# A change to a kernel

A Trainium2 kernel in Tile for eight cores. Each change is traced through the code before it is run; then its result is given, and at the end why.

## The inputs

From the reference program:

~~~python
kernel_name = 'mk_conv_preact_d2_conv_nhwc16_8150a6'
_drawn_inputs = setup_float32
def setup_float32(seed: int = 0):
    np.random.seed(seed)
    _w = jnp.asarray
    def _rec_inputs():
        import jax
        import jax.numpy as jnp
        _gk = jax.random.key(0)
        x = -7.109e-05 + 0.9999 * jax.random.normal(jax.random.fold_in(_gk, 1), (64, 256, 256, 16), jnp.float32)
        return x
    x = _rec_inputs()
    def _L0_conv_setup():
        import jax, jax.numpy as jnp
        import numpy as np
        from jax import lax
        N, H, W, C = (64, 256, 256, 16)
        O, K = (16, 3)
        key = jax.random.key(0)
        k_in, k_u, k_v, k_w = jax.random.split(key, 4)
        u = jax.random.normal(k_u, (O, K), dtype=jnp.float32) * np.sqrt(2.0 / (O + K)).astype(np.float32)
        v = jax.random.normal(k_v, (O, K), dtype=jnp.float32) * np.sqrt(2.0 / (O + K)).astype(np.float32)
        w = jax.random.normal(k_w, (O, C), dtype=jnp.float32) * np.sqrt(2.0 / (O + C)).astype(np.float32)
        b = jnp.zeros((O,), dtype=jnp.float32)
        inputs = jax.random.normal(k_in, (N, H, W, C), dtype=jnp.float32)
        return {'inputs': inputs, 'u': u, 'v': v, 'w': w, 'b': b}
    _L0_conv_all = _L0_conv_setup()
    _L0_conv_in = {k: v for k, v in _L0_conv_all.items() if k in ('u', 'v', 'w', 'b', )}
    del _L0_conv_all
    def _L1_conv_setup():
        import jax, jax.numpy as jnp
        import numpy as np
        from jax import lax
        N, H, W, C = (64, 256, 256, 16)
        O, K = (16, 3)
        key = jax.random.key(0)
        k_in, k_u, k_v, k_w = jax.random.split(key, 4)
        u = jax.random.normal(k_u, (O, K), dtype=jnp.float32) * np.sqrt(2.0 / (O + K)).astype(np.float32)
        v = jax.random.normal(k_v, (O, K), dtype=jnp.float32) * np.sqrt(2.0 / (O + K)).astype(np.float32)
        w = jax.random.normal(k_w, (O, C), dtype=jnp.float32) * np.sqrt(2.0 / (O + C)).astype(np.float32)
        b = jnp.zeros((O,), dtype=jnp.float32)
        inputs = jax.random.normal(k_in, (N, H, W, C), dtype=jnp.float32)
        return {'inputs': inputs, 'u': u, 'v': v, 'w': w, 'b': b}
    _L1_conv_all = _L1_conv_setup()
    _L1_conv_in = {k: v for k, v in _L1_conv_all.items() if k in ('u', 'v', 'w', 'b', )}
    del _L1_conv_all
    return {
        "x": x,
        "L0_conv_u": _L0_conv_in["u"],
        "L0_conv_v": _L0_conv_in["v"],
        "L0_conv_w": _L0_conv_in["w"],
        "L0_conv_b": _L0_conv_in["b"],
        "L1_conv_u": _L1_conv_in["u"],
        "L1_conv_v": _L1_conv_in["v"],
        "L1_conv_w": _L1_conv_in["w"],
        "L1_conv_b": _L1_conv_in["b"],
    }
def setup_float32(seed=0):
    import zlib
    import numpy as np
    out = dict(_drawn_inputs(seed))
    spreads = {'L0_conv_b': (0.0, 0.1), 'L1_conv_b': (0.0, 0.1)}
    factors = {}
    for name, (base, spread) in spreads.items():
        noise = np.random.default_rng([zlib.crc32(name.encode()), seed]).standard_normal(out[name].shape)
        drawn = base * np.exp(spread * noise) if base else spread * noise
        out[name] = jnp.asarray(drawn.astype(out[name].dtype))
    for name, factor in factors.items():
        out[name] = (out[name] * factor).astype(out[name].dtype)
    return out
def setup_inputs():
    return {k: jnp.asarray(v).astype(jnp.bfloat16) for k, v in setup_float32(0).items()}
~~~

## The kernel

This version passes the check below.

~~~python
from contextlib import ExitStack
import numpy as np
from concourse import mybir, bass
from concourse.libnrt import PhysicalAddress, get_dma_mask_from_physical, logical_to_physical_core_id
F32 = mybir.dt.float32
BF = mybir.dt.bfloat16
ALU = mybir.AluOpType
ACTF = mybir.ActivationFunctionType
POOL = mybir.EngineType.Pool
PERIODS = 9
def input_shard_spec():
    return {}
def _tables():
    p = np.arange(128)
    r, wi, c = p // 64, (p // 16) % 4, p % 16
    mc = (c[:, None] == np.arange(16)[None]).astype(np.float32)
    wo = np.arange(6) - 1
    mu = np.zeros((128, 3, 6), np.float32)
    for j in range(3):
        mu[:, j, :] = (wi[:, None] - wo[None] + 1) == j
    mv = np.zeros((128, 3, 3), np.float32)
    for i in range(3):
        for ro in range(2):
            mv[:, i, ro] = (r - ro + 1) == i
        mv[:, i, 2] = np.where(r == 0, i == 2, i == 0)
    mg = np.zeros((128, 2, 32), np.float32)
    for g in range(8):
        mg[:, :, g * 4 : g * 4 + 4] = ((c // 2) == g)[:, None, None]
    ident = np.eye(128, dtype=np.float32)
    return np.concatenate([a.reshape(128, -1) for a in (mc, mu, mv, mg, ident)], axis=1)
def kernel(tc, ins, outs):
    nc = tc.nc
    x, out = ins["x"], outs[0]
    ov = out[:].rearrange("n (p r) w c -> n p r (w c)", r=2)
    pid = nc.sync.partition_id()
    tab = _tables()
    tabd = nc.inline_tensor(tab, name="tables")
    groups = [list(range(8))]
    def image(k, r):
        if k < 4:
            return 8 * k + r
        if k < 8:
            return 31 + 7 * (k - 4) + r if r else None
        return {1: 61, 2: 62, 3: 63, 4: 60}.get(r)
    def image_index(k):
        if k < 4:
            return pid + 8 * k
        if k < 8:
            return pid + (31 + 7 * (k - 4))
        return (pid & 3) + 60
    with (
        tc.sbuf_pool(name="const", bufs=1) as const,
        tc.sbuf_pool(name="xp", bufs=1) as xp,
        tc.sbuf_pool(name="op", bufs=4) as op,
        tc.sbuf_pool(name="sm", bufs=2) as sm,
        tc.psum_pool(name="ptp", bufs=2) as ptp,
        tc.psum_pool(name="pcv", bufs=3) as pcv,
        ExitStack() as late,
    ):
        setup_pool = tc.sbuf_pool(name="setup", bufs=1)
        su = setup_pool.__enter__()
        nc.scalar.preload_act_table(ACTF.Sqrt)
        X = {}
        XB = [xp.tile([128, 2, 4096], BF, name=f"x{i}") for i in range(4)]
        def load(k, parts):
            X[k] = XB[k % 4]
            src = x[bass.ds(image_index(k), 1)].rearrange("n (p r) w c -> (n p) r (w c)", r=2)
            def go():
                n = 4096 // parts
                for h in range(parts):
                    nc.sync.dma_start(out=X[k][:, :, h * n : (h + 1) * n], in_=src[:, :, h * n : (h + 1) * n])
            if k < 4:
                go()
            else:
                with tc.If(pid > 0):
                    go()
        load(0, 4)
        T = su.tile([128, tab.shape[1]], F32, name="T")
        nc.scalar.dma_start(out=T[:], in_=tabd[:])
        us = su.tile([128, 2, 16, 3], BF, name="us")
        vs = su.tile([128, 2, 16, 3], BF, name="vs")
        ws = su.tile([128, 2, 16, 16], BF, name="ws")
        bs = su.tile([128, 2, 16], BF, name="bs")
        for L in range(2):
            for t, nm in ((us, "u"), (vs, "v"), (ws, "w")):
                src = ins[f"L{L}_conv_{nm}"][:, :].flatten().rearrange("(o f) -> o f", o=1)
                nc.scalar.dma_start(out=t[:, L].rearrange("p a b -> p (a b)"), in_=src.broadcast_to([128, src.shape[1]]))
            src = ins[f"L{L}_conv_b"][:].rearrange("(o f) -> o f", o=1)
            nc.scalar.dma_start(out=bs[:, L], in_=src.broadcast_to([128, 16]))
        for k in range(1, 4):
            load(k, 2)
        o = 0
        mc = T[:, o : o + 16]
        o += 16
        mu = T[:, o : o + 18].rearrange("p (j w) -> p j w", j=3)
        o += 18
        mv = T[:, o : o + 9].rearrange("p (i r) -> p i r", i=3)
        o += 9
        mgt = const.tile([128, 2, 32], F32, name="mgt")
        mg = mgt[:]
        nc.gpsimd.tensor_copy(out=mg, in_=T[:, o : o + 64].rearrange("p (s g) -> p s g", s=2))
        o += 64
        ident = const.tile([128, 128], BF, name="ident")
        nc.gpsimd.tensor_copy(out=ident[:], in_=T[:, o : o + 128])
        ones = const.tile([128, 128], BF, name="ones")
        nc.gpsimd.memset(ones[:], 1.0 / 128)
        onesf = const.tile([128, 128], F32, name="onesf")
        nc.gpsimd.memset(onesf[:], 1.0 / 512)
        epst = const.tile([128, 1], F32, name="epst")
        nc.gpsimd.memset(epst[:], 1e-5)
        sts = [const.tile([128, 2, 8, 4], F32, name=f"st{i}") for i in range(2)]
        for t in sts:
            nc.gpsimd.memset(t[:], 0.0)
        junk = const.tile([128, 2, 128, 2], BF, name="junk")
        XTs = [const.tile([128, 64, 132], BF, name=f"xt{i}") for i in range(2)]
        for xt in XTs:
            nc.gpsimd.memset(xt[:, :, 1:2], 0.0)
            nc.gpsimd.memset(xt[:, :, 130:131], 0.0)
        Ws, brow = [], []
        for L in range(2):
            wm = su.tile([128, 16, 16], F32, name="wm")
            nc.gpsimd.tensor_tensor(out=wm[:], in0=ws[:, L], in1=mc.unsqueeze(1).broadcast_to([128, 16, 16]), op=ALU.mult)
            A = su.tile([128, 16], F32, name="A")
            nc.vector.tensor_reduce(out=A[:], in_=wm[:], op=ALU.add, axis=mybir.AxisListType.X)
            U = su.tile([128, 6, 16], F32, name="U")
            V = su.tile([128, 3, 16], F32, name="V")
            for dst, m, src, n in ((U, mu, us, 6), (V, mv, vs, 3)):
                for j in range(3):
                    a = m[:, j, :].unsqueeze(2).broadcast_to([128, n, 16])
                    b = src[:, L, :, j].unsqueeze(1).broadcast_to([128, n, 16])
                    if j == 0:
                        nc.gpsimd.tensor_tensor(out=dst[:], in0=a, in1=b, op=ALU.mult)
                    else:
                        t = su.tile([128, 6, 16], F32, name="tmpw")
                        nc.gpsimd.tensor_tensor(out=t[:, :n], in0=a, in1=b, op=ALU.mult)
                        nc.gpsimd.tensor_tensor(out=dst[:], in0=dst[:], in1=t[:, :n], op=ALU.add)
            nc.gpsimd.tensor_tensor(out=V[:], in0=V[:], in1=A[:].unsqueeze(1).broadcast_to([128, 3, 16]), op=ALU.mult)
            W = const.tile([128, 3, 6, 16], BF, name=f"W{L}")
            for rr in range(3):
                nc.gpsimd.tensor_tensor(out=W[:, rr], in0=U[:], in1=V[:, rr].unsqueeze(1).broadcast_to([128, 6, 16]), op=ALU.mult)
            br = const.tile([128, 32, 16], BF, name=f"br{L}")
            nc.gpsimd.tensor_copy(out=br[:], in_=bs[:, L].unsqueeze(1).broadcast_to([128, 32, 16]))
            Ws.append(W)
            brow.append(br)
        setup_pool.__exit__(None, None, None)
        slp = late.enter_context(tc.sbuf_pool(name="sl", bufs=3, reuse_waits="tile"))
        NACT = 4
        def stat_ops(bn, st, xt, half, nact):
            v = xt[:].rearrange("p r (w c) -> p r w c", c=16)
            def one(g):
                src = v[:, :, half * 128 : (half + 1) * 128, 2 * g : 2 * g + 2]
                if g < 8 - nact:
                    nc.vector.bn_stats(out=bn[:, g, half, :], in_=src)
                else:
                    nc.scalar.activation(out=junk[:], in_=src, func=ACTF.Identity, scale=1.0 / 256, accum_out=st[:, 0, g, half : half + 1])
                    nc.scalar.activation(out=junk[:], in_=src, func=ACTF.Square, scale=1.0 / 16, accum_out=st[:, 1, g, half : half + 1])
            order = [g for p in zip(range(8 - nact), range(8 - nact, 8)) for g in p] if nact == 4 else list(range(8))
            return [lambda g=g: one(g) for g in order]
        def finish_stats(bn, st, nact):
            n = 8 - nact
            t = bn[:, :n].rearrange("p g h (e s) -> p (g h e) s", s=3)
            s0 = st[:, 0, :n].rearrange("p g k -> p (g k)")
            s1 = st[:, 1, :n].rearrange("p g k -> p (g k)")
            nc.vector.tensor_copy(out=s0, in_=t[:, :, 1])
            sq = sm.tile([128, 32], F32, name="sq")
            nc.vector.tensor_tensor(out=sq[:, : 4 * n], in0=t[:, :, 1], in1=t[:, :, 1], op=ALU.mult)
            nc.vector.scalar_tensor_tensor(out=s1, in0=t[:, :, 2], scalar=1.0 / 256, in1=sq[:, : 4 * n], op0=ALU.mult, op1=ALU.add)
            ps = ptp.tile([128, 2, 32], F32, name="pstat", tag="tp")
            nc.tensor.matmul(ps[:].rearrange("p a b -> p (a b)"), lhsT=onesf[:], rhs=st[:].rearrange("p a g b -> p (a g b)"), start=True, stop=True)
            pr = sm.tile([128, 2, 32], F32, name="pr")
            nc.vector.tensor_tensor(out=pr[:], in0=ps[:], in1=mg, op=ALU.mult)
            me = sm.tile([128, 2], F32, name="me")
            nc.vector.tensor_reduce(out=me[:], in_=pr[:], op=ALU.add, axis=mybir.AxisListType.X)
            var = sm.tile([128, 1], F32, name="var")
            nc.vector.scalar_tensor_tensor(out=var[:], in0=me[:, 0:1], scalar=me[:, 0:1], in1=me[:, 1:2], op0=ALU.mult, op1=ALU.subtract)
            nc.vector.tensor_scalar(out=var[:], in0=var[:], scalar1=-1.0, scalar2=0.0, op0=ALU.mult, op1=ALU.max)
            sd = sm.tile([128, 1], F32, name="sd")
            nc.scalar.activation(out=sd[:], in_=var[:], func=ACTF.Sqrt, bias=epst[:])
            rs = sm.tile([128, 1], F32, name="rs")
            nc.vector.reciprocal(out=rs[:], in_=sd[:])
            nb = sm.tile([128, 1], F32, name="nb")
            nc.vector.scalar_tensor_tensor(out=nb[:], in0=me[:, 0:1], scalar=-1.0, in1=rs[:], op0=ALU.mult, op1=ALU.mult)
            return rs, nb
        def transposes(i, xt, XT, rs, nb):
            tp = ptp.tile([128, 8, 128], BF, name="tp")
            for b in range(8):
                for r in range(2):
                    nc.tensor.transpose(out=tp[64 * r : 64 * r + 64, b], in_=xt[:, r, (8 * i + b) * 64 : (8 * i + b + 1) * 64], identity=ident[:])
            nc.scalar.activation(out=XT[:, 8 * i : 8 * i + 8, 2:130], in_=tp[:], func=ACTF.Identity, scale=rs[:], bias=nb[:])
        def conv(L, g, XT):
            ps = pcv.tile([128, 2, 512], F32, name="cps")
            W = Ws[L]
            for ro in range(2):
                nc.tensor.matmul(ps[:, ro], lhsT=ones[:], rhs=brow[L][:].rearrange("p a b -> p (a b)"), start=True, stop=False, skip_group_check=True)
            jobs = []
            for bi in range(-1, 9):
                b = 8 * g + bi
                if not 0 <= b < 64:
                    continue
                a, z = max(-1, -4 * bi), min(4, 31 - 4 * bi)
                jobs.append((b, (4 * bi + a) * 16, (4 * bi + z + 1) * 16, a + 1, z + 2))
            for b, c0, c1, a, z in jobs:
                for ro in range(2):
                    nc.tensor.matmul(ps[:, ro, c0:c1], lhsT=XT[:, b, 2:130], rhs=W[:, ro, a:z].rearrange("p a b -> p (a b)"), start=False, stop=False, skip_group_check=True)
            for n, (b, c0, c1, a, z) in enumerate(jobs):
                last = n == len(jobs) - 1
                nc.tensor.matmul(ps[:, 0, c0:c1], lhsT=XT[64:128, b, 1:129], rhs=W[64:128, 2, a:z].rearrange("p a b -> p (a b)"), start=False, stop=last, skip_group_check=True)
                nc.tensor.matmul(ps[:, 1, c0:c1], lhsT=XT[0:64, b, 3:131], rhs=W[0:64, 2, a:z].rearrange("p a b -> p (a b)"), start=False, stop=last, skip_group_check=True)
            return ps
        def gather(k, q, oc):
            senders = [r for r in range(1, 8) if image(k, r) is not None]
            slot = slp.tile([128, 7, 2, 1024], BF, name="slot")
            with tc.collective(replica_groups=groups, sems=1, shared_outs=[slot[:]], alternate_barrier_sems=True) as cc:
                for arm in tc.SwitchCoreId([POOL]):
                    rank = arm.logical % 8
                    base = arm.logical - rank
                    phys = [logical_to_physical_core_id(base + r, arm.node_id_4, trn_type="TRN2") for r in range(8)]
                    me = arm.pa.phys
                    if rank in senders:
                        pa = PhysicalAddress.from_phys(phys[0], node_id=arm.node_id_4)
                        cc.remote_dma(
                            slot[:, rank - 1],
                            oc[:],
                            remote_sem=cc.sems[0],
                            pid=pa.pnc,
                            routing_id=pa.rid,
                            dma_engine_mask=get_dma_mask_from_physical(me, phys[0]),
                        )
                    else:
                        cc.wait_entry_barrier(synchronizes=[slot[:]])
                        if rank == 0:
                            tot = sum(bin(get_dma_mask_from_physical(phys[r], me)).count("1") for r in senders)
                            cc.wait_inc(cc.sems[0], tot, acquire=[slot[:]])
            with tc.If(pid == 0):
                if image(k, 0) is not None:
                    nc.sync.dma_start(out=ov[image(k, 0), :, :, q * 1024 : (q + 1) * 1024], in_=oc[:])
                for r in senders:
                    nc.sync.dma_start(out=ov[image(k, r), :, :, q * 1024 : (q + 1) * 1024], in_=slot[:, r - 1])
        BN = {}
        def bnt(key):
            BN[key] = sm.tile([128, 8, 2, 6], F32, name=f"bn{key[1]}")
            return BN[key]
        def layer(L, k):
            XT = XTs[L]
            nact = NACT if L == 0 else 0
            norm = {}
            oc = {}
            def first():
                norm["s"] = finish_stats(BN.pop((k, L)), sts[L], nact)
                if L == 0:
                    bnt((k, 1))
                transposes(0, X[k], XT, *norm["s"])
            def step(g):
                if g < 7:
                    transposes(g + 1, X[k], XT, *norm["s"])
                ps = conv(L, g, XT)
                sl = slice(g * 512, (g + 1) * 512)
                if L == 0:
                    nc.vector.scalar_tensor_tensor(out=X[k][:, :, sl], in0=ps[:], scalar=0.0, in1=X[k][:, :, sl], op0=ALU.max, op1=ALU.add)
                    if g in (3, 7):
                        for f in stat_ops(BN[k, 1], sts[1], X[k], g // 4, 0):
                            f()
                else:
                    if g % 2 == 0:
                        oc["t"] = op.tile([128, 2, 1024], BF, name="oc")
                    o = oc["t"]
                    nc.vector.scalar_tensor_tensor(out=o[:, :, (g % 2) * 512 : (g % 2 + 1) * 512], in0=ps[:], scalar=0.0, in1=X[k][:, :, sl], op0=ALU.max, op1=ALU.add)
                    if g % 2 == 1:
                        gather(k, g // 2, o)
            return [first] + [lambda g=g: step(g) for g in range(8)]
        def stats0(k):
            bnt((k, 0))
            return stat_ops(BN[k, 0], sts[0], X[k], 0, NACT) + stat_ops(BN[k, 0], sts[0], X[k], 1, NACT)
        for f in stats0(0):
            f()
        for f in layer(0, 0):
            f()
        for f in stats0(1):
            f()
        for k in range(PERIODS):
            if 1 <= k and k + 3 < PERIODS:
                load(k + 3, 2)
            b = layer(1, k)
            a = layer(0, k + 1) if k + 1 < PERIODS else []
            s0 = stats0(k + 2) if k + 2 < PERIODS else []
            for i in range(max(len(a), len(b) + 1)):
                if i < len(a):
                    a[i]()
                if 1 <= i <= len(b):
                    b[i - 1]()
                for f in s0[2 * i : 2 * i + 2]:
                    f()
~~~

## The check

Each version is built for the chip and then run in the instruction-level simulator with its race detector on. The run must end, and the outputs must be finite and agree with the reference within bounds. A version can fail by a data race, a semaphore race, a deadlock, NaN or inf, wrong values, a read of memory that it has not written, or a refusal by the build. The simulator fills memory that was never written with NaN and refuses most reads of bytes that still belong to an earlier tile. Tile gives a tile its slot at its first write; tiles of one tag take their slots in the order in which the code first writes them, while other ready work may be reordered; a deadlock over slots is found when the kernel is built.

## Change 1, to the kernel above

~~~diff
--- before.py
+++ after.py
@@ -23,9 +23,9 @@
         for ro in range(2):
             mv[:, i, ro] = (r - ro + 1) == i
         mv[:, i, 2] = np.where(r == 0, i == 2, i == 0)
-    mg = np.zeros((128, 2, 32), np.float32)
+    mg = np.zeros((128, 2, 64), np.float32)
     for g in range(8):
-        mg[:, :, g * 4 : g * 4 + 4] = ((c // 2) == g)[:, None, None]
+        mg[:, :, g * 8 : g * 8 + 8] = ((c // 2) == g)[:, None, None]
     ident = np.eye(128, dtype=np.float32)
     return np.concatenate([a.reshape(128, -1) for a in (mc, mu, mv, mg, ident)], axis=1)
 def kernel(tc, ins, outs):
@@ -96,21 +96,18 @@
         o += 18
         mv = T[:, o : o + 9].rearrange("p (i r) -> p i r", i=3)
         o += 9
-        mgt = const.tile([128, 2, 32], F32, name="mgt")
+        mgt = const.tile([128, 2, 64], F32, name="mgt")
         mg = mgt[:]
-        nc.gpsimd.tensor_copy(out=mg, in_=T[:, o : o + 64].rearrange("p (s g) -> p s g", s=2))
-        o += 64
+        nc.gpsimd.tensor_copy(out=mg, in_=T[:, o : o + 128].rearrange("p (s g) -> p s g", s=2))
+        o += 128
         ident = const.tile([128, 128], BF, name="ident")
         nc.gpsimd.tensor_copy(out=ident[:], in_=T[:, o : o + 128])
         ones = const.tile([128, 128], BF, name="ones")
-        nc.gpsimd.memset(ones[:], 1.0 / 128)
+        nc.gpsimd.memset(ones[:], 1.0 / 64)
         onesf = const.tile([128, 128], F32, name="onesf")
         nc.gpsimd.memset(onesf[:], 1.0 / 512)
         epst = const.tile([128, 1], F32, name="epst")
         nc.gpsimd.memset(epst[:], 1e-5)
-        sts = [const.tile([128, 2, 8, 4], F32, name=f"st{i}") for i in range(2)]
-        for t in sts:
-            nc.gpsimd.memset(t[:], 0.0)
         junk = const.tile([128, 2, 128, 2], BF, name="junk")
         XTs = [const.tile([128, 64, 132], BF, name=f"xt{i}") for i in range(2)]
         for xt in XTs:
@@ -138,79 +135,110 @@
             W = const.tile([128, 3, 6, 16], BF, name=f"W{L}")
             for rr in range(3):
                 nc.gpsimd.tensor_tensor(out=W[:, rr], in0=U[:], in1=V[:, rr].unsqueeze(1).broadcast_to([128, 6, 16]), op=ALU.mult)
-            br = const.tile([128, 32, 16], BF, name=f"br{L}")
-            nc.gpsimd.tensor_copy(out=br[:], in_=bs[:, L].unsqueeze(1).broadcast_to([128, 32, 16]))
+            br = const.tile([128, 16], BF, name=f"br{L}")
+            nc.gpsimd.tensor_copy(out=br[:], in_=bs[:, L])
             Ws.append(W)
             brow.append(br)
         setup_pool.__exit__(None, None, None)
-        slp = late.enter_context(tc.sbuf_pool(name="sl", bufs=3, reuse_waits="tile"))
-        NACT = 4
-        def stat_ops(bn, st, xt, half, nact):
-            v = xt[:].rearrange("p r (w c) -> p r w c", c=16)
-            def one(g):
-                src = v[:, :, half * 128 : (half + 1) * 128, 2 * g : 2 * g + 2]
-                if g < 8 - nact:
-                    nc.vector.bn_stats(out=bn[:, g, half, :], in_=src)
-                else:
-                    nc.scalar.activation(out=junk[:], in_=src, func=ACTF.Identity, scale=1.0 / 256, accum_out=st[:, 0, g, half : half + 1])
-                    nc.scalar.activation(out=junk[:], in_=src, func=ACTF.Square, scale=1.0 / 16, accum_out=st[:, 1, g, half : half + 1])
-            order = [g for p in zip(range(8 - nact), range(8 - nact, 8)) for g in p] if nact == 4 else list(range(8))
-            return [lambda g=g: one(g) for g in order]
-        def finish_stats(bn, st, nact):
-            n = 8 - nact
-            t = bn[:, :n].rearrange("p g h (e s) -> p (g h e) s", s=3)
-            s0 = st[:, 0, :n].rearrange("p g k -> p (g k)")
-            s1 = st[:, 1, :n].rearrange("p g k -> p (g k)")
-            nc.vector.tensor_copy(out=s0, in_=t[:, :, 1])
-            sq = sm.tile([128, 32], F32, name="sq")
-            nc.vector.tensor_tensor(out=sq[:, : 4 * n], in0=t[:, :, 1], in1=t[:, :, 1], op=ALU.mult)
-            nc.vector.scalar_tensor_tensor(out=s1, in0=t[:, :, 2], scalar=1.0 / 256, in1=sq[:, : 4 * n], op0=ALU.mult, op1=ALU.add)
-            ps = ptp.tile([128, 2, 32], F32, name="pstat", tag="tp")
-            nc.tensor.matmul(ps[:].rearrange("p a b -> p (a b)"), lhsT=onesf[:], rhs=st[:].rearrange("p a g b -> p (a g b)"), start=True, stop=True)
-            pr = sm.tile([128, 2, 32], F32, name="pr")
-            nc.vector.tensor_tensor(out=pr[:], in0=ps[:], in1=mg, op=ALU.mult)
-            me = sm.tile([128, 2], F32, name="me")
-            nc.vector.tensor_reduce(out=me[:], in_=pr[:], op=ALU.add, axis=mybir.AxisListType.X)
-            var = sm.tile([128, 1], F32, name="var")
-            nc.vector.scalar_tensor_tensor(out=var[:], in0=me[:, 0:1], scalar=me[:, 0:1], in1=me[:, 1:2], op0=ALU.mult, op1=ALU.subtract)
-            nc.vector.tensor_scalar(out=var[:], in0=var[:], scalar1=-1.0, scalar2=0.0, op0=ALU.mult, op1=ALU.max)
-            sd = sm.tile([128, 1], F32, name="sd")
-            nc.scalar.activation(out=sd[:], in_=var[:], func=ACTF.Sqrt, bias=epst[:])
-            rs = sm.tile([128, 1], F32, name="rs")
-            nc.vector.reciprocal(out=rs[:], in_=sd[:])
-            nb = sm.tile([128, 1], F32, name="nb")
-            nc.vector.scalar_tensor_tensor(out=nb[:], in0=me[:, 0:1], scalar=-1.0, in1=rs[:], op0=ALU.mult, op1=ALU.mult)
-            return rs, nb
-        def transposes(i, xt, XT, rs, nb):
+        nearp = late.enter_context(tc.sbuf_pool(name="near", bufs=3, reuse_waits="tile"))
+        farp = late.enter_context(tc.sbuf_pool(name="far", bufs=3, reuse_waits="tile"))
+        class Stats:
+            def __init__(self, L, k, parts, nact):
+                self.xt, self.parts, self.nact, self.n = X[k], parts, nact, 8 - nact
+                self.e = 512 // parts
+                self.bn = sm.tile([128, 8, parts, 6], F32, name=f"bn{L}")
+                self.st = sm.tile([128, 2, 8, 2 * parts], F32, name=f"st{L}")
+                if nact:
+                    nc.gpsimd.memset(self.st[:, :, self.n :], 0.0)
+            def src(self, g, part):
+                w = 256 // self.parts
+                v = self.xt[:].rearrange("p r (w c) -> p r w c", c=16)
+                return v[:, :, part * w : (part + 1) * w, 2 * g : 2 * g + 2]
+            def dve(self, part):
+                return [lambda g=g: nc.vector.bn_stats(out=self.bn[:, g, part, :], in_=self.src(g, part)) for g in range(self.n)]
+            def act(self, part):
+                def one(g, f, i):
+                    c = 256.0 * 2 / self.parts
+                    w = 256 // self.parts
+                    nc.scalar.activation(
+                        out=junk[:, :, :w], in_=self.src(g, part), func=f, scale=1.0 / c if i == 0 else 1.0 / c**0.5,
+                        accum_out=self.st[:, i, g, part : part + 1],
+                    )
+                return [lambda g=g, i=i, f=f: one(g, f, i) for g in range(self.n, 8) for i, f in enumerate((ACTF.Identity, ACTF.Square))]
+            def p1(self):
+                n, m = self.n, self.n * 2 * self.parts
+                t = self.bn[:, :n].rearrange("p g h (e s) -> p (g h e) s", s=3)
+                s0 = self.st[:, 0, :n].rearrange("p g k -> p (g k)")
+                s1 = self.st[:, 1, :n].rearrange("p g k -> p (g k)")
+                nc.vector.tensor_copy(out=s0, in_=t[:, :, 1])
+                sq = sm.tile([128, 64], F32, name="sq")
+                nc.vector.tensor_tensor(out=sq[:, :m], in0=t[:, :, 1], in1=t[:, :, 1], op=ALU.mult)
+                nc.vector.scalar_tensor_tensor(out=s1, in0=t[:, :, 2], scalar=self.parts / 512.0, in1=sq[:, :m], op0=ALU.mult, op1=ALU.add)
+            def mm(self):
+                w = 16 * self.parts
+                self.ps = ptp.tile([128, 2, 64], F32, name="pstat", tag="tp")
+                rhs = self.st[:].rearrange("p a g b -> p (a g b)")
+                nc.tensor.matmul(self.ps[:].rearrange("p a b -> p (a b)")[:, : 2 * w], lhsT=onesf[:], rhs=rhs, start=True, stop=True)
+            def p2(self):
+                q = self.parts
+                pr = sm.tile([128, 2, 8, q * 2], F32, name=f"pr{q}")
+                psv = self.ps[:].rearrange("p a b -> p (a b)")[:, : 32 * q].rearrange("p (a g b) -> p a g b", a=2, g=8)
+                msk = mg.rearrange("p a (g b) -> p a g b", b=8)[:, :, :, : 2 * q]
+                self.me = sm.tile([128, 2], F32, name="me")
+                nc.vector.scalar_tensor_tensor(out=pr[:], in0=psv, scalar=2.0 / q, in1=msk, op0=ALU.mult, op1=ALU.mult)
+                nc.vector.tensor_reduce(out=self.me[:], in_=pr[:].rearrange("p a g b -> p a (g b)"), op=ALU.add, axis=mybir.AxisListType.X)
+                var = sm.tile([128, 1], F32, name="var")
+                me = self.me
+                nc.vector.scalar_tensor_tensor(out=var[:], in0=me[:, 0:1], scalar=me[:, 0:1], in1=me[:, 1:2], op0=ALU.mult, op1=ALU.subtract)
+                nc.vector.tensor_scalar(out=var[:], in0=var[:], scalar1=-1.0, scalar2=0.0, op0=ALU.mult, op1=ALU.max)
+                self.sd = sm.tile([128, 1], F32, name="sd")
+                nc.scalar.activation(out=self.sd[:], in_=var[:], func=ACTF.Sqrt, bias=epst[:])
+            def p3(self):
+                self.rs = sm.tile([128, 1], F32, name="rs")
+                nc.vector.reciprocal(out=self.rs[:], in_=self.sd[:])
+                self.nb = sm.tile([128, 1], F32, name="nb")
+                nc.vector.scalar_tensor_tensor(out=self.nb[:], in0=self.me[:, 0:1], scalar=-1.0, in1=self.rs[:], op0=ALU.mult, op1=ALU.mult)
+        ST = {}
+        def transposes(k, i):
             tp = ptp.tile([128, 8, 128], BF, name="tp")
             for b in range(8):
                 for r in range(2):
-                    nc.tensor.transpose(out=tp[64 * r : 64 * r + 64, b], in_=xt[:, r, (8 * i + b) * 64 : (8 * i + b + 1) * 64], identity=ident[:])
-            nc.scalar.activation(out=XT[:, 8 * i : 8 * i + 8, 2:130], in_=tp[:], func=ACTF.Identity, scale=rs[:], bias=nb[:])
-        def conv(L, g, XT):
-            ps = pcv.tile([128, 2, 512], F32, name="cps")
-            W = Ws[L]
-            for ro in range(2):
-                nc.tensor.matmul(ps[:, ro], lhsT=ones[:], rhs=brow[L][:].rearrange("p a b -> p (a b)"), start=True, stop=False, skip_group_check=True)
-            jobs = []
+                    nc.tensor.transpose(out=tp[64 * r : 64 * r + 64, b], in_=X[k][:, r, (8 * i + b) * 64 : (8 * i + b + 1) * 64], identity=ident[:])
+            return tp
+        def evacuate(L, k, i, tp):
+            s = ST[L, k]
+            nc.scalar.activation(out=XTs[L][:, 8 * i : 8 * i + 8, 2:130], in_=tp[:], func=ACTF.Identity, scale=s.rs[:], bias=s.nb[:])
+        def blocks(g):
             for bi in range(-1, 9):
                 b = 8 * g + bi
-                if not 0 <= b < 64:
-                    continue
-                a, z = max(-1, -4 * bi), min(4, 31 - 4 * bi)
-                jobs.append((b, (4 * bi + a) * 16, (4 * bi + z + 1) * 16, a + 1, z + 2))
-            for b, c0, c1, a, z in jobs:
+                if 0 <= b < 64:
+                    a, z = max(-1, -4 * bi), min(4, 31 - 4 * bi)
+                    yield b, (4 * bi + a) * 16, (4 * bi + z + 1) * 16, a + 1, z + 2
+        def conv_halves(L, g, ps):
+            W, XT = Ws[L], XTs[L]
+            br = brow[L][:].unsqueeze(1).broadcast_to([128, 32, 16])
+            nc.tensor.matmul(ps[:, 0], lhsT=ones[64:128, :], rhs=br[64:128], start=True, stop=False, skip_group_check=True)
+            nc.tensor.matmul(ps[:, 1], lhsT=ones[0:64, :], rhs=br[0:64], start=True, stop=False, skip_group_check=True)
+            for b, c0, c1, a, z in blocks(g):
+                nc.tensor.matmul(ps[:, 0, c0:c1], lhsT=XT[64:128, b, 1:129], rhs=W[64:128, 2, a:z].rearrange("p a b -> p (a b)"), start=False, stop=False, skip_group_check=True)
+                nc.tensor.matmul(ps[:, 1, c0:c1], lhsT=XT[0:64, b, 3:131], rhs=W[0:64, 2, a:z].rearrange("p a b -> p (a b)"), start=False, stop=False, skip_group_check=True)
+        def conv_main(L, g, ps):
+            W, XT = Ws[L], XTs[L]
+            jobs = list(blocks(g))
+            for n, (b, c0, c1, a, z) in enumerate(jobs):
                 for ro in range(2):
-                    nc.tensor.matmul(ps[:, ro, c0:c1], lhsT=XT[:, b, 2:130], rhs=W[:, ro, a:z].rearrange("p a b -> p (a b)"), start=False, stop=False, skip_group_check=True)
-            for n, (b, c0, c1, a, z) in enumerate(jobs):
-                last = n == len(jobs) - 1
-                nc.tensor.matmul(ps[:, 0, c0:c1], lhsT=XT[64:128, b, 1:129], rhs=W[64:128, 2, a:z].rearrange("p a b -> p (a b)"), start=False, stop=last, skip_group_check=True)
-                nc.tensor.matmul(ps[:, 1, c0:c1], lhsT=XT[0:64, b, 3:131], rhs=W[0:64, 2, a:z].rearrange("p a b -> p (a b)"), start=False, stop=last, skip_group_check=True)
-            return ps
+                    nc.tensor.matmul(ps[:, ro, c0:c1], lhsT=XT[:, b, 2:130], rhs=W[:, ro, a:z].rearrange("p a b -> p (a b)"), start=False, stop=n == len(jobs) - 1, skip_group_check=True)
+        def finish_layer(L, k, g, ps, oc):
+            sl = slice(g * 512, (g + 1) * 512)
+            o = X[k][:, :, sl] if L == 0 else oc[:, :, (g % 2) * 512 : (g % 2 + 1) * 512]
+            nc.vector.scalar_tensor_tensor(out=o, in0=ps[:], scalar=0.0, in1=X[k][:, :, sl], op0=ALU.max, op1=ALU.add)
+        turn = [0]
         def gather(k, q, oc):
             senders = [r for r in range(1, 8) if image(k, r) is not None]
-            slot = slp.tile([128, 7, 2, 1024], BF, name="slot")
-            with tc.collective(replica_groups=groups, sems=1, shared_outs=[slot[:]], alternate_barrier_sems=True) as cc:
+            halves = [[r for r in senders if r < 4], [r for r in senders if r >= 4]]
+            slots = [nearp.tile([128, 3, 2, 1024], BF, name="near"), farp.tile([128, 4, 2, 1024], BF, name="far")]
+            turn[0] += 1
+            with tc.collective(replica_groups=groups, sems=2, shared_outs=[s[:] for s in slots], stream=f"s{turn[0] % 3}") as cc:
                 for arm in tc.SwitchCoreId([POOL]):
                     rank = arm.logical % 8
                     base = arm.logical - rank
@@ -218,75 +246,138 @@
                     me = arm.pa.phys
                     if rank in senders:
                         pa = PhysicalAddress.from_phys(phys[0], node_id=arm.node_id_4)
+                        h = rank // 4
                         cc.remote_dma(
-                            slot[:, rank - 1],
+                            slots[h][:, rank - (1 if h == 0 else 4)],
                             oc[:],
-                            remote_sem=cc.sems[0],
+                            remote_sem=cc.sems[h],
                             pid=pa.pnc,
                             routing_id=pa.rid,
                             dma_engine_mask=get_dma_mask_from_physical(me, phys[0]),
                         )
                     else:
-                        cc.wait_entry_barrier(synchronizes=[slot[:]])
+                        cc.wait_entry_barrier(synchronizes=[s[:] for s in slots])
                         if rank == 0:
-                            tot = sum(bin(get_dma_mask_from_physical(phys[r], me)).count("1") for r in senders)
-                            cc.wait_inc(cc.sems[0], tot, acquire=[slot[:]])
+                            for h in range(2):
+                                if halves[h]:
+                                    tot = sum(bin(get_dma_mask_from_physical(phys[r], me)).count("1") for r in halves[h])
+                                    cc.wait_inc(cc.sems[h], tot, acquire=[slots[h][:]])
+            def store(r, src):
+                nc.sync.dma_start(out=ov[image(k, r), :, :, q * 1024 : (q + 1) * 1024], in_=src)
             with tc.If(pid == 0):
                 if image(k, 0) is not None:
-                    nc.sync.dma_start(out=ov[image(k, 0), :, :, q * 1024 : (q + 1) * 1024], in_=oc[:])
+                    store(0, oc[:])
                 for r in senders:
-                    nc.sync.dma_start(out=ov[image(k, r), :, :, q * 1024 : (q + 1) * 1024], in_=slot[:, r - 1])
-        BN = {}
-        def bnt(key):
-            BN[key] = sm.tile([128, 8, 2, 6], F32, name=f"bn{key[1]}")
-            return BN[key]
-        def layer(L, k):
-            XT = XTs[L]
-            nact = NACT if L == 0 else 0
-            norm = {}
-            oc = {}
-            def first():
-                norm["s"] = finish_stats(BN.pop((k, L)), sts[L], nact)
-                if L == 0:
-                    bnt((k, 1))
-                transposes(0, X[k], XT, *norm["s"])
-            def step(g):
-                if g < 7:
-                    transposes(g + 1, X[k], XT, *norm["s"])
-                ps = conv(L, g, XT)
-                sl = slice(g * 512, (g + 1) * 512)
-                if L == 0:
-                    nc.vector.scalar_tensor_tensor(out=X[k][:, :, sl], in0=ps[:], scalar=0.0, in1=X[k][:, :, sl], op0=ALU.max, op1=ALU.add)
-                    if g in (3, 7):
-                        for f in stat_ops(BN[k, 1], sts[1], X[k], g // 4, 0):
-                            f()
-                else:
-                    if g % 2 == 0:
+                    store(r, slots[r // 4][:, r - (1 if r < 4 else 4)])
+        def slots():
+            A = [(0, k, g) for k in range(PERIODS) for g in range(8)]
+            B = [(1, k, g) for k in range(PERIODS) for g in range(8)]
+            seq = [(a, None) for a in A[:8]]
+            seq += [(None, None)] + [(None, b) for b in B[:2]]
+            seq += list(zip(A[8:14], B[2:8]))
+            seq += [(a, None) for a in A[14:19]]
+            rest = len(A) - 19
+            seq += list(zip(A[19:], B[8 : 8 + rest]))
+            seq += [(None, b) for b in B[8 + rest :]]
+            return seq
+        seq = slots()
+        where = {j: t for t, pair in enumerate(seq) for j in pair if j}
+        following = {}
+        for L in range(2):
+            line = sorted((j for j in where if j[0] == L), key=lambda j: j[1:])
+            following.update(zip(line, line[1:]))
+        first_evac = {}
+        for t, pair in enumerate(seq):
+            for L, k, g in filter(None, pair):
+                if g == 0:
+                    prev = where.get((L, k - 1, 7))
+                    first_evac[L, k] = t - 1
+        pend_dve, pend_act = [], []
+        def push(L, k, part):
+            s = ST[L, k]
+            d = first_evac[L, k]
+            pend_dve.extend((d, f) for f in s.dve(part))
+            pend_act.extend((d, f) for f in s.act(part))
+        def take(pend, t, n):
+            pend.sort(key=lambda x: x[0])
+            got = []
+            while pend and (len(got) < n or pend[0][0] <= t):
+                got.append(pend.pop(0)[1])
+            return got
+        def new_stats0(k):
+            if k < PERIODS:
+                ST[0, k] = Stats(0, k, 2, 4 if k else 3)
+                for part in range(2):
+                    push(0, k, part)
+        order = {mybir.EngineType.PE, mybir.EngineType.DVE, mybir.EngineType.Activation}
+        with tc.manual_schedule(engines=order):
+            tps, psums, oc = {}, {}, {}
+            s = ST[0, 0] = Stats(0, 0, 2, 3)
+            for part in range(2):
+                for f in s.dve(part):
+                    f()
+                for f in s.act(part):
+                    f()
+            s.p1()
+            s.mm()
+            s.p2()
+            s.p3()
+            tps[0, 0, 0] = transposes(0, 0)
+            evacuate(0, 0, 0, tps.pop((0, 0, 0)))
+            new_stats0(1)
+            loaded = 4
+            for t, pair in enumerate(seq):
+                now = [j for j in pair if j]
+                nxt = []
+                for L in range(2):
+                    cand = [j for j in (seq[t + 1] if t + 1 < len(seq) else ()) if j and j[0] == L and j[2] == 0]
+                    mine = [j for j in now if j[0] == L]
+                    if mine and mine[0][2] < 7:
+                        nxt.append(following[mine[0]])
+                    elif cand:
+                        nxt.append(cand[0])
+                starts = [j for j in nxt if j[2] == 0]
+                for j in starts:
+                    for f in take(pend_dve, t, 0):
+                        f()
+                    for f in take(pend_act, t, 0):
+                        f()
+                    ST[j[:2]].p1()
+                def prepare(js):
+                    for j in js:
+                        tps[j] = transposes(j[1], j[2])
+                    for j in js:
+                        evacuate(*j, tps.pop(j))
+                prepare([j for j in nxt if j not in starts])
+                for L, k, g in now:
+                    psums[L] = pcv.tile([128, 2, 512], F32, name="cps")
+                    conv_halves(L, g, psums[L])
+                for j in starts:
+                    ST[j[:2]].mm()
+                    ST[j[:2]].p2()
+                    ST[j[:2]].p3()
+                prepare(starts)
+                for L, k, g in now:
+                    conv_main(L, g, psums[L])
+                two = len(now) == 2
+                for f in take(pend_dve, t, 3 if two else 2):
+                    f()
+                for f in take(pend_act, t, 3 if two else 2):
+                    f()
+                for L, k, g in now:
+                    if L == 1 and g % 2 == 0:
                         oc["t"] = op.tile([128, 2, 1024], BF, name="oc")
-                    o = oc["t"]
-                    nc.vector.scalar_tensor_tensor(out=o[:, :, (g % 2) * 512 : (g % 2 + 1) * 512], in0=ps[:], scalar=0.0, in1=X[k][:, :, sl], op0=ALU.max, op1=ALU.add)
-                    if g % 2 == 1:
-                        gather(k, g // 2, o)
-            return [first] + [lambda g=g: step(g) for g in range(8)]
-        def stats0(k):
-            bnt((k, 0))
-            return stat_ops(BN[k, 0], sts[0], X[k], 0, NACT) + stat_ops(BN[k, 0], sts[0], X[k], 1, NACT)
-        for f in stats0(0):
-            f()
-        for f in layer(0, 0):
-            f()
-        for f in stats0(1):
-            f()
-        for k in range(PERIODS):
-            if 1 <= k and k + 3 < PERIODS:
-                load(k + 3, 2)
-            b = layer(1, k)
-            a = layer(0, k + 1) if k + 1 < PERIODS else []
-            s0 = stats0(k + 2) if k + 2 < PERIODS else []
-            for i in range(max(len(a), len(b) + 1)):
-                if i < len(a):
-                    a[i]()
-                if 1 <= i <= len(b):
-                    b[i - 1]()
-                for f in s0[2 * i : 2 * i + 2]:
-                    f()
+                    finish_layer(L, k, g, psums[L], oc.get("t"))
+                    if L == 0:
+                        parts = 4 if k == 0 else 2
+                        if (1, k) not in ST:
+                            ST[1, k] = Stats(1, k, parts, 2 if k == 0 else 0)
+                        if (g + 1) % (8 // parts) == 0:
+                            push(1, k, g * parts // 8)
+                        if g == 0:
+                            new_stats0(k + 1) if k else None
+                    else:
+                        if g % 2 == 1:
+                            gather(k, g // 2, oc["t"])
+                        if g == 7 and k + 4 < PERIODS:
+                            load(k + 4, 2)
~~~

### Trace

1. The hunks in diff order.
   - `_tables`: `mg` widens from 32 to 64 columns, 8 per group.
   - Constants: `mgt` is widened, the offset `o` steps by 128, `ones` becomes 1/64, and the persistent `sts` tiles with their memsets go.
   - `br`: shrinks to [128,16].
   - Pools: `sl` becomes `near` (3 slots of 3 images) and `far` (3 slots of 4).
   - Statistics: class `Stats` allocates `bn`/`st` per layer and image, with 2 or 4 parts.
   - Convolution: split into `conv_halves`, which opens the group, and `conv_main`, which closes it.
   - `gather`: two semaphores, two slots, `stream=f"s{turn[0] % 3}"`, and no `alternate_barrier_sems`.
   - Driver: a turn list `seq` under `tc.manual_schedule` for PE, DVE and Activation.

2. Table offsets. The widths are 16, 18, 9, 128 and 128. `mg` is read from 43 to 171 and `ident` from 171 to 299, and the concatenation has 299 columns. This agrees.

3. Is the statistics scale right for both part counts? A part has 1024/parts elements, so each bn_stats half counts 512/parts. The factor `self.parts / 512.0` turns count times variance into variance. A group has 128 partitions times 2·parts entries. `onesf` 1/512 times `2.0 / q` gives 1/(256q), which is the mean. On ScalarE, c = 512/parts makes each accumulated sum equal two half means. For parts = 2, c is 256, the old constant. The scale holds.

4. Who writes every `st` byte before `mm` reads all of it? With `nact` = 0, `p1` fills 8·2·parts entries in each of the two rows. With `nact` = 4, 3 or 2, `self.st[:, :, self.n :]` is zeroed, accum_out then overwrites columns 0..parts-1, and `p1` fills the groups below n. For parts = 4 the matmul has 128 columns, and `psv` reads 32·4 = 128. The mask takes 8 of 8 columns, or 4 of 8 for parts = 2. Nothing is left unwritten.

5. Bias. `ones[64:128]` contracts 64 rows at 1/64, giving exactly b. The moving operand `br[64:128]` is [64,32,16] with a zero step, 512 elements into one bank of 512 fp32. Partition starts 64 and 64 agree, as do 0 and 0. The output is written as [128,512] while the operand is three-dimensional; the counts match, though the builder's shape check is not printed.

6. Accumulation. The bias matmul with `start=True` is first in each of the two banks of `cps` and covers all 512 columns. `conv_halves` puts row tile 64 only in bank 0 and row tile 0 only in bank 1. The full-height matmuls follow in queue order, and the Trainium skill's TensorE page states that MATMULs start and complete in program order. Intervening transposes and `pstat` use `ptp` banks. The total is 2 + 3·2 = 8 banks. No second `first_mm` enters an open bank.

7. Turns by hand. t=0..7 run image 0 of layer 0; t=8 is empty; t=9,10 run B0,B1; t=11..16 pair A8..A13 with B2..B7; t=17..21 run A14..A18; from t=22 A19+ pairs with B8+. At t=8, B0 is a candidate start, its deadline is 8, and `take(pend_dve, t, 0)` drains all items due, including the part pushed at t=7. At t=10 A8 starts. At t=21 B8 starts, after A15 ended image 1 in layer 0 at t=18. For later images A(8k+7) runs at 8k+10 and B(8k) is prepared at 8k+13. `blocks(g)` needs block 8g+8, and the turn of g evacuates group g+1 before the convolutions. The edge block is present.

8. Does `prepare(starts)` overwrite XT under a live convolution? At a turn with g=7 it writes blocks 0..7 of the next image, while g=7 reads 55..63. These are disjoint.

9. Slots in `sm` with two buffers: do both layers sharing `rs` and `nb` lock up? The order is (0,0), (1,0) at t=8, (0,1) at t=10, (0,2) at t=18, (1,1) at t=21, (0,3) at t=26, (1,2) at t=29. The third needs (0,0), last used at t=6. (0,2) needs (1,0), last used at t=15. (1,1) needs (0,1), last used at t=17. (0,3) needs (0,2), t=25; (1,2) needs (1,1), t=28. Each release precedes its reuse in the ordered queues. In `ptp` two transposes are evacuated before `pstat` takes a slot. No cycle appears.

10. Loads. `load(4)` is written after (1,0,7) at t=16, into buffer 0. `new_stats0(4)` comes at A24, t=27; `load(5)` at t=29 precedes A32 at t=35. `X[k]` therefore exists when `Stats` reads it, and Tile orders the reuse.

11. SBUF in bytes per partition. XB 65536, XT 33792, `op` 16384, near plus far 36864 + 49152 = 86016: 201728. The other constants are W 1152, br 64, mgt 512, ident 256, ones 256, onesf 512, junk 1024, epst 32: 3808. `sm` is 2·(384+768+256+512+256+256+512) = 5888, plus five small tags padded to 32 twice, 320. The sum is 211744 against about 212,800. It fits with about 1,100 to spare.

12. Gather indices. Ranks 1..3 go to near 0..2 and ranks 4..7 to far 0..3; the stores use the same arithmetic. In period 8 the senders are 1..4, so far receives only rank 4 and only that part is read. Each semaphore's total sums its own half's masks.

13. Can increments of two gathers mix? Data semaphores: core 0 offers the slots of gather n+3 only after its stores of n, which follow both `wait_inc` calls. Barrier semaphores: alternation is removed, but three stream names rotate and consecutive gathers use different ones. A peer reaching n+3 has passed n, n+1 and n+2 in Pool order. Whether a ready signal may run ahead of an unfinished wait on another core is not in the printed lines; three slots per pool bound how far it runs. This stays the open risk, without a shown failing order.

14. Weighing. Scales, masks, block ranges, slots and space close by count. The riskiest new access is the remote write into `near`/`far` under rotating streams, closed for core 0's later reads by the two `wait_inc` acquires. The broadcast bias operand comes second. The forecast is a pass, with a semaphore race the likeliest alternative.

Verdict before the run: it passes the check (chance of passing: 66 in 100).

### Result

The version failed with a semaphore race.

~~~text
concourse.bass_interp.WorkerRaceCondition: Worker process crashed during simulation: 6 (exit code 1)
Worker 6 raised bass_rust.SemaphoreRace: Pool (I-1032) waits for semaphore $255 monotonic_255 >= 16, which can be met by core 5 (I-1026) (incremented it to 2), core 1 (I-1026) (incremented it to 4), core 3 (I-1026) (incremented it to 6), core 2 (I-1026) (incremented it to 8), core 0 (I-1026) (incremented it to 10), core 7 (I-1026) (incremented it to 12), core 6 (I-1026) (incremented it to 14), core 4 (I-1026) (incremented it to 16) and also by core 1 (I-1026) (incremented it to 4), core 3 (I-1026) (incremented it to 6), core 2 (I-1026) (incremented it to 8), core 0 (I-1026) (incremented it to  [cut]
~~~

## Trying a fix

Core 5's Pool wait I-1032 for `$255 >= 16` counts eight ready signals of 2, all from I-1026; the second list is cut, so its late signal is likely the next gather of that stream. Step 13 left this open. `stream=f"s{turn[0] % 3}"` brings gather n+3 back to the stream of n, and `alternate_barrier_sems=True` was dropped. A core that has passed barrier n may signal n+3: this proves that core 5 signalled n, not that it finished waiting. The signal is ordered after neither that wait nor all its counted increments. A repair can separate n from n+3 inside a stream. Alternation does so; n+6 then follows barrier n+3, and core 5 signals n+3 only after its wait at n on the reused slots. The rotation can stay.

~~~diff
--- before.py
+++ after.py
@@ -239,5 +239,5 @@
             slots = [nearp.tile([128, 3, 2, 1024], BF, name="near"), farp.tile([128, 4, 2, 1024], BF, name="far")]
             turn[0] += 1
-            with tc.collective(replica_groups=groups, sems=2, shared_outs=[s[:] for s in slots], stream=f"s{turn[0] % 3}") as cc:
+            with tc.collective(replica_groups=groups, sems=2, shared_outs=[s[:] for s in slots], alternate_barrier_sems=True, stream=f"s{turn[0] % 3}") as cc:
                 for arm in tc.SwitchCoreId([POOL]):
                     rank = arm.logical % 8
~~~

Gathers n and n+3 no longer share a ready semaphore, and the first reuse, at n+6, is held behind the barrier of n+3. Slots, space and data counts stay as they were. The new risks are that the builder may refuse alternation together with a named stream, that more semaphores are needed, and that a data semaphore or a later stage of the new schedule hides a second fault. A pass is still the likelier result. Chance of passing: 77 in 100.

The patched version passed the check.

The run confirms that restoring `alternate_barrier_sems=True` with the rotating streams kept is enough for the check; the patched version was not run on a chip. It does not show which later signal entered the race, since the try guessed at the cut list. The patch ends the reported race by separating neighbouring rounds of a stream. It takes back only the change's removal of alternation, in the one `tc.collective` call, and keeps the rest of the change.

## Why change 1 failed

For a wait for at least a count, an increment that the wait did not count is safe when it is ordered after the wait or after the increments that the wait counted. A barrier's ready signals need such an order as much as data does. Before the change all gathers were in one unnamed stream and `alternate_barrier_sems=True` gave neighbouring rounds different barrier semaphores.

The data counts did not take over that work, because `cc.wait_inc` is declared on rank 0 alone.

On a chip no harm is shown by the code or message, and only the checker objects.

The trace in hindsight. Step 13 reached the place and let it go: "alternation is removed, but three stream names rotate". It took rotation for a replacement of alternation, though a stream name returns after three gathers. It then left the overlap as "the open risk, without a shown failing order", and step 14 forecast a pass. The patched version keeps the rotation and passes with alternation back.

Three slots bound core 0's data, but they do not order a peer's signal against another core's wait. Step 13's "A peer reaching n+3 has passed n, n+1 and n+2 in Pool order" speaks of that peer alone, and `order` names PE, DVE and Activation but not Pool.

Step 13 also says that core 0's stores "follow both `wait_inc` calls". These calls make later accesses of `slots[h][:]` wait. The store from `oc[:]` is not held by them, and from period 4 on it is absent, since `image(k, 0)` is None. Step 14 ranks the remote write as the riskiest new access, while the reported race is on the barrier's own increments.

To carry over. When a change to a repeated collective alters which rounds share a barrier semaphore, by its streams or by `alternate_barrier_sems`, check that each later signal on that semaphore is ordered after the receiving core's earlier wait, or after the increments which that wait counted. Rotating three stream names did not replace alternation here.
